# A change to a kernel

A Trainium2 kernel in Tile for eight cores. Each change is traced through the code before it is run; then its result is given, and at the end why.

## The inputs

From the reference program:

~~~python
kernel_name = 'mk_seq_postln_d1_jaxref_r4_01a5a1'
~~~

The reference program's inputs, by name, type and shape, before any split over the cores:

~~~text
L0_attn_x: bfloat16 [8, 512, 256]
L0_attn_Wkqv: bfloat16 [4, 256, 768]
L0_attn_Wm1: bfloat16 [4, 256, 512]
L0_attn_bm1: bfloat16 [4, 512]
L0_attn_Wm2: bfloat16 [4, 256, 256]
L0_attn_bm2: bfloat16 [4, 256]
L0_attn_gn_g: bfloat16 [4, 256]
L0_attn_gn_b: bfloat16 [4, 256]
L0_attn_Wf1: bfloat16 [4, 256, 512]
L0_attn_bf1: bfloat16 [4, 512]
L0_attn_Wf2: bfloat16 [4, 512, 256]
L0_attn_bf2: bfloat16 [4, 256]
L0_attn_ln_g: bfloat16 [4, 256]
L0_attn_ln_b: bfloat16 [4, 256]
L0_ffn_Wr: bfloat16 [256, 8]
L0_ffn_br: bfloat16 [8]
L0_ffn_W1: bfloat16 [8, 256, 1024]
L0_ffn_b1: bfloat16 [8, 1024]
L0_ffn_W2: bfloat16 [8, 1024, 256]
L0_ffn_b2: bfloat16 [8, 256]
~~~

## The kernel

This version passes the check below. Parts that the changes do not touch are left out, as marked.

~~~python
import numpy as np
import concourse.bass as bass
from concourse import mybir
BF = mybir.dt.bfloat16
F32 = mybir.dt.float32
HF = mybir.dt.float16
I32 = mybir.dt.int32
ALU = mybir.AluOpType
ACTF = mybir.ActivationFunctionType
AX = mybir.AxisListType
L, T, D = 4, 512, 256
E, F = 8, 1024
H = 256
QM, QA, QB, QK = 1597263007.0, -3.2380736180447443, 4.713306446460327, 6.127038652446029
QC = QK ** -0.5
def input_shard_spec():
    return {"L0_attn_x": (("core_a", "core_b", "hbm"), None, None)}
def kernel(tc, ins, outs):
    nc = tc.nc
    out = outs[0]
    PE, ACT, DVE, POOL, SP = nc.tensor, nc.scalar, nc.vector, nc.gpsimd, nc.sync
    x_in = ins["L0_attn_x"]
# ... lines 23 to 37 left out
    ):
        def psA(shape, dtype=F32):
            return psp.tile(shape, dtype, tag="pa", name="pa", bufs=4)
        def psB(shape, dtype=F32):
            return psp.tile(shape, dtype, tag="pb", name="pb", bufs=4)
        def rsqrt(vk, n):
            z, w, t, r = (small.tile([128, n], F32, name=f"rq{i}_{n}") for i in range(4))
            DVE.tensor_scalar(z[:].bitcast(I32), vk.bitcast(I32), -0.5, QM, op0=ALU.mult, op1=ALU.add)
            if n == 1:
                DVE.scalar_tensor_tensor(w[:], in0=z[:], scalar=z[:, 0:1], in1=vk, op0=ALU.mult, op1=ALU.mult)
            else:
                DVE.tensor_mul(w[:], z[:], z[:])
                DVE.tensor_mul(w[:], w[:], vk)
            DVE.scalar_tensor_tensor(t[:], in0=w[:], scalar=QA, in1=w[:], op0=ALU.add, op1=ALU.mult)
            i = DVE.scalar_tensor_tensor(r[:], in0=t[:], scalar=QB, in1=z[:], op0=ALU.add, op1=ALU.mult)
            return r, i
        def order(later, earlier):
            tc.add_manual_dep(later.ins, earlier.ins.name, mybir.DependencyInfo(mybir.DependencyClass.NoSync, mybir.DependencyReason.DATA), reason="order")
        pe_order = tc.manual_schedule(engines={mybir.EngineType.PE})
        identf = const.tile([128, 128], F32, name="identf")
        POOL.memset(identf[:], 1.0)
        POOL.affine_select(out=identf[:], in_=identf[:], compare_op=ALU.is_equal, fill=0.0, base=0, pattern=[[-1, 128]], channel_multiplier=1)
        ident = const.tile([128, 128], BF, name="ident")
        DVE.tensor_copy(ident[:], identf[:])
        identh = const.tile([128, 128], HF, name="identh")
        DVE.tensor_copy(identh[:], identf[:])
        mask2 = const.tile([128, H], F32, name="mask2")
# ... lines 65 to 67 left out
        epsc = const.tile([128, 2], F32, name="epsc")
        DVE.memset(epsc[:, 0:1], 0.0)
        DVE.memset(epsc[:, 1:2], 1e-5)
        ones = const.tile([128, 1], HF, name="ones")
        DVE.memset(ones[:], 1.0)
        onesp = const.tile([128, 128], F32, name="onesp")
        DVE.memset(onesp[:], 1.0 / 128.0)
        junk = const.tile([128, 512], BF, name="junk")
        DVE.memset(junk[:], 0.0)
        def warm(n, behind=None, pool=psA):
            p = pool([128, 512])
            for _ in range(n):
                i = PE.matmul(p[:], lhsT=junk[:, 0:128], rhs=junk[:], start=True, stop=True, skip_group_check=True)
                if behind is not None:
                    order(i, behind)
        x0N = const.tile([128, 4, D], BF, name="x0N")
        wsb = {}
        def loadw(name, key, l, cols, kc, eng=SP):
            t = wts.tile([128, kc, cols], BF, name=f"{key}_{l}")
            eng.dma_start(out=t[:], in_=ins["L0_attn_" + name][l].rearrange("(c p) n -> p c n", p=128))
            wsb[key, l] = t
# ... lines 89 to 93 left out
        rowsA = const.tile([80, 128], BF, name="rowsA")
# ... lines 95 to 107 left out
        rn = const.tile([128, 4], F32, name="rn")
        POOL.dma_start(out=rn[:], in_=rn_dram[:])
        lgr = const.tile([128, L, D], BF, name="lgr")
        lbr = const.tile([128, L, D], BF, name="lbr")
# ... lines 112 to 114 left out
        rowsB = const.tile([64, 128], BF, name="rowsB")
# ... lines 116 to 121 left out
        ktab = const.tile([128, 3, 2, 8], F32, name="ktab")
        br_bc = const.tile([128, E], BF, name="br_bc")
        wr_sb = const.tile([128, 2, E], BF, name="wr_sb")
        b2_sb = const.tile([E, D], BF, name="b2_sb")
# ... lines 126 to 131 left out
        for e in range(E):
            t = wts.tile([128, 2, F], BF, name=f"w1_{e}")
            SP.dma_start(out=t[:], in_=W1[e].rearrange("(c p) n -> p c n", p=128))
            w1_sb.append(t)
            t = wts.tile([128, F // 128, D], BF, name=f"w2_{e}")
# ... lines 137 to 141 left out
        x0T = [const.tile([128, 2, H], HF, name=f"x0T{h}") for h in range(2)]
# ... lines 143 to 148 left out
        cols = const.tile([128, 80], F32, name="cols")
        gbf = const.tile([128, 8], F32, name="gbf")
        bf2b = const.tile([128, 8], BF, name="bf2b")
        bm2b = const.tile([128, 8], BF, name="bm2b")
        gnc = const.tile([128, 8], F32, name="gnc")
        def columns():
            pb = psA([128, 128], BF)
            PE.transpose(pb[:, 0:80], rowsA[:], ident[0:80, 0:80])
            DVE.tensor_copy(cols[:], pb[:, 0:80])
            DVE.tensor_add(gbf[:], grp("L0_attn_gn_b"), grp("L0_attn_bf2"))
            DVE.tensor_copy(bf2b[:], grp("L0_attn_bf2"))
            DVE.tensor_copy(bm2b[:], grp("L0_attn_bm2"))
            DVE.tensor_scalar_mul(gnc[:], grp("L0_attn_gn_g"), QC)
        def col(n, l, c, per=2):
            i = off[n] + l * per + c
            return cols[:, i:i + 1]
        def grp(n, cnt=8):
            return cols[:, off[n]:off[n] + cnt]
        x0lb = [const.tile([128, 2, D], HF, name=f"x0lb{h}") for h in range(2)]
# ... lines 168 to 170 left out
        x1N = [const.tile([128, 2, D], HF, name=f"x1N{h}") for h in range(2)]
        def norm_stats(ps, behind=(None, None)):
            s6 = small.tile([128, 2, 6], F32, name="s6")
            m2 = small.tile([128, 2, 2], F32, name="m2")
            for t in range(2):
                i = DVE.bn_stats(s6[:, t, :], ps[t])
                if behind[t] is not None:
                    order(i, behind[t])
                DVE.bn_aggr(m2[:, t, :], s6[:, t, :])
            vk = small.tile([128, 2], F32, name="vk")
            DVE.tensor_scalar(vk[:], m2[:, :, 1], 1e-5, QK, op0=ALU.add, op1=ALU.mult)
            r, i = rsqrt(vk[:], 2)
            return m2, r, i
        x1T = [const.tile([128, 2, H], HF, name=f"x1T{h}") for h in range(2)]
        class Layer:
            def __init__(self, l, xT):
                self.l, self.xT = l, xT
                self.W, self.m1, self.m2, self.f1, self.f2 = (wsb[k, l] for k in ("kqv", "m1", "m2", "f1", "f2"))
                self.kT, self.qT, self.v, self.sd, self.rd, self.rvN, self.rvT, self.u, self.hgb, self.y, self.g, self.nat, self.x = ({} for _ in range(13))
                self.ft, self.ps, self.pm = {}, {}, {}
            def fold_turn(self, parts, pool):
                for i, key in parts:
                    p = pool([128, 2, D], BF)
                    for o in range(2):
                        for c in range(2):
                            PE.transpose(p[:, o, c * 128:(c + 1) * 128], self.W[:, c, i * D + o * 128:i * D + (o + 1) * 128], ident[:])
                    t = act.tile([128, 2, D], BF, name=f"fold{key}", bufs=1)
                    ACT.copy(t[:], p[:])
                    self.ft[key] = t
            def fold_qk(self):
                p = psB([128, 2, D])
                for d in range(2):
                    for o in range(2):
                        PE.matmul(p[:, d, :], lhsT=self.ft["q"][:, o, d * 128:(d + 1) * 128], rhs=self.ft["k"][:, o, :],
                                  start=(o == 0), stop=(o == 1), skip_group_check=True)
                self.A = act.tile([128, 2, D], HF, name="foldA", bufs=2)
                ACT.mul(self.A[:], p[:], 1.0 / 16.0)
            def fold_vm(self):
                ps = []
                for d in range(2):
                    p = psB([128, 2 * D])
                    for o in range(2):
                        PE.matmul(p[:], lhsT=self.ft["v"][:, o, d * 128:(d + 1) * 128], rhs=self.m1[:, o, :], start=(o == 0), stop=(o == 1))
                    ps.append(p)
                self.vm_psum = ps
            def fold_vm_copy(self, after):
                m1 = act.tile([128, 2, 2 * D], HF, name="foldM", bufs=1)
                for d in range(2):
                    order(DVE.tensor_copy(m1[:, d, :], self.vm_psum[d][:]), after)
                self.m1 = m1
            def query(self, h):
                p = psA([128, 2, H])
                for c in range(2):
                    for m in range(2):
                        PE.matmul(p[:, m, :], lhsT=self.A[:, c, m * 128:(m + 1) * 128], rhs=self.xT[h][:, c, :],
                                  start=(c == 0 and m == 0), stop=(c == 1), skip_group_check=True)
                self.qT[h] = act.tile([128, 2, H], HF, name=f"qT{h}", bufs=1)
                (ACT.copy if h else DVE.tensor_copy)(self.qT[h][:], p[:])
            def values(self, h):
                n = act.tile([128, 2, D], HF, name=f"v{h}", bufs=1)
                if h == 0:
                    for t in range(2):
                        POOL.tensor_mul(n[:, t, :], self.nat_in[h][:, t, :], lgr[:, self.l - 1, :])
                        self.v_done = POOL.tensor_add(n[:, t, :], n[:, t, :], lbr[:, self.l - 1, :])
                else:
                    DVE.tensor_mul(n[:], self.nat_in[h][:], lgr[:, self.l - 1:self.l, :].to_broadcast([128, 2, D]))
                    DVE.tensor_add(n[:], n[:], lbr[:, self.l - 1:self.l, :].to_broadcast([128, 2, D]))
                self.v[h] = n
            def kq(self, h):
                for dst, base, nm in ((self.kT, 0, "kT"), (self.qT, 256, "qT")):
                    p = psA([128, 2, H])
                    for m in range(2):
                        for c in range(2):
                            PE.matmul(p[:, m, :], lhsT=self.W[:, c, base + m * 128:base + (m + 1) * 128], rhs=self.xT[h][:, c, :],
                                      start=(c == 0), stop=(c == 1), skip_group_check=True)
                    dst[h] = act.tile([128, 2, H], HF, name=nm + str(h), bufs=1)
                    if base == 0:
                        ACT.copy(dst[h][:], p[:])
                    else:
                        DVE.tensor_scalar_mul(dst[h][:], p[:], 1.0 / 16.0)
            def residual(self, h):
                hg = act.tile([128, 2, H], HF, name=f"hgb{h}", bufs=1)
                for c in range(2):
                    i = POOL.tensor_scalar_add(hg[:, c, :], self.xT[h][:, c, :], gbf[:, self.l * 2 + c:self.l * 2 + c + 1])
                    if self.l:
                        order(i, self.v_done)
                self.hgb[h] = hg
            def diag(self, h):
                p = psA([128, 3, 128])
                for j in range(2):
                    for c in range(2):
                        PE.matmul(p[:, 0:3:2, :] if j == 0 else p[:, 1, :], lhsT=self.kT[h][:, c, j * 128:(j + 1) * 128], rhs=self.qT[h][:, c, j * 128:H],
                                  start=(c == 0), stop=(c == 1), skip_group_check=True)
                s = act.tile([128, 384], HF, name=f"sd{h}", bufs=1)
                DVE.tensor_mul(s[:, 0:H], p[:, 0:2, :].rearrange("p b i -> p (b i)"), mask2[:])
                ACT.copy(s[:, H:384], p[:, 2, :])
                self.sd[h] = s
            def cross(self):
                p = psA([128, 2, H])
                for j in range(2):
                    for c in range(2):
                        PE.matmul(p[:, j, :], lhsT=self.kT[0][:, c, j * 128:(j + 1) * 128], rhs=self.qT[1][:, c, :],
                                  start=(c == 0), stop=(c == 1), skip_group_check=True)
                self.so = act.tile([128, 2, H], HF, name="so", bufs=1)
                ACT.copy(self.so[:, 0, :], p[:, 0, :])
                DVE.tensor_copy(self.so[:, 1, :], p[:, 1, :])
            def vproj(self, h):
                p = psA([128, 2, D])
                for t in range(2):
                    for c in range(2):
                        PE.matmul(p[:, t, :], lhsT=self.xT[h][:, c, t * 128:(t + 1) * 128], rhs=self.W[:, c, 512:768],
                                  start=(c == 0), stop=(c == 1), skip_group_check=True)
                self.v[h] = act.tile([128, 2, D], HF, name=f"v{h}", bufs=1)
                ACT.copy(self.v[h][:], p[:])
            def blocks(self, h, i):
                own = [(self.v[h][:, 0, :], self.sd[h][:, i * H:i * H + 128])]
                if i == 1:
                    own.append((self.v[h][:, 1, :], self.sd[h][:, 128:H]))
                if h == 1:
                    own = [(self.v[0][:, j, :], self.so[:, j, i * 128:i * 128 + 128]) for j in range(2)] + own
                return own
            def denom(self, h):
                p = psB([128, 2])
                for i in range(2):
                    bl = self.blocks(h, i)
                    for k, (_, s) in enumerate(bl):
                        PE.matmul(p[:, i:i + 1], lhsT=s, rhs=ones[:], start=(k == 0), stop=(k == len(bl) - 1), skip_group_check=True)
                r = small.tile([128, 2], F32, name=f"rd{h}")
                DVE.tensor_reduce(out=r[:], in_=p[:].unsqueeze(2), axis=AX.X, op=ALU.add, apply_absolute_value=True)
                DVE.tensor_max(r[:], r[:], rn[:, 2 * h:2 * h + 2])
                DVE.reciprocal(r[:], r[:])
                self.rd[h] = r
            def mix(self, h):
                ps = [psA([128, D])[:] for _ in range(2)]
                n = act.tile([128, 2, D], HF, name=f"rvN{h}", bufs=1)
                for i in range(2):
                    bl = self.blocks(h, i)
                    for k, (v, s) in enumerate(bl):
                        PE.matmul(ps[i], lhsT=s, rhs=v, start=(k == 0), stop=(k == len(bl) - 1), skip_group_check=True)
                for i in range(2):
                    if i == 1:
                        ACT.mul(n[:, i, :], ps[i], self.rd[h][:, i:i + 1])
                    else:
                        DVE.tensor_scalar_mul(n[:, i, :], ps[i], self.rd[h][:, i:i + 1])
                self.rvN[h] = n
            def turn(self, h):
                p = psA([128, 2, H], HF)
                for c in range(2):
                    for t in range(2):
                        PE.transpose(p[:, c, t * 128:(t + 1) * 128], self.rvN[h][:, t, c * 128:(c + 1) * 128], identh[:])
                t = act.tile([128, 2, H], HF, name=f"rvT{h}", bufs=1)
                self.turned = DVE.tensor_copy(t[:], p[:])
                self.rvT[h] = t
            def gated(self, h):
                sg = act.tile([128, 2, H], HF, name=f"sg{h}", bufs=1)
                u = act.tile([128, 2, H], HF, name=f"uT{h}", bufs=1)
                for gate in (1, 0):
                    if gate and h == 0:
                        p = [psB([128, H])[:] for _ in range(2)]
                    else:
                        bank = psB([128, 2, H])
                        p = [bank[:, f, :] for f in range(2)]
                    for f in range(2):
# ... lines 334 to 342 left out
            def gate_mul(self, h):
                p, sg, u = self.gated_in
                for f in range(2):
                    i = DVE.scalar_tensor_tensor(u[:, f, :], in0=p[f], scalar=col("L0_attn_bm1", self.l, f, 4), in1=sg[:, f, :], op0=ALU.add, op1=ALU.mult)
                self.u[h] = u
            def pre_norm(self):
                self.pst = psA([128, 2])
                PE.matmul(self.pst[:], lhsT=onesp[:], rhs=epsc[:], start=True, stop=False)
                self.gall = small.tile([128, 4], F32, name="gall")
                POOL.tensor_copy(self.gall[:, 0:2], gnc[:, self.l * 2:self.l * 2 + 2])
            def proj_bias(self, h):
                if h == 1:
                    bank = psA([128, 2, H])
                    pm = [bank[:, m, :] for m in range(2)]
                else:
                    pm = [psA([128, H])[:] for m in range(2)]
                for m in range(2):
                    b = self.l * 2 + m
                    PE.matmul(pm[m], lhsT=ident[:], rhs=bm2b[:, b:b + 1].to_broadcast([128, H]), start=(m == 0 or h == 0), stop=False, skip_group_check=True)
                self.pm[h] = pm
                if h == 1:
                    self.bank = bank
            def proj(self, h):
                pm = self.pm[h]
                if h == 1:
                    self.st = small.tile([128, 3, 6], F32, name="st")
                for c in range(2):
                    for m in range(2):
                        PE.matmul(pm[m], lhsT=self.m2[:, c, m * 128:(m + 1) * 128], rhs=self.u[h][:, c, :],
                                  start=False, stop=(c == 1), skip_group_check=True)
                if h == 1:
                    DVE.bn_stats(self.st[:, 0, :], self.bank[:].rearrange("p m t -> p (m t)"))
                else:
                    for m in range(2):
                        DVE.bn_stats(self.st[:, 1 + m, :], pm[m])
                self.pm[h] = pm
            def ffn_bias(self):
                self.bfc = const.tile([128, 4], F32, name=f"bfc{self.l}")
                pb = psA([128, 4])
                for f in range(4):
                    for c in range(2):
                        PE.matmul(pb[:, f:f + 1], lhsT=self.f1[:, c, f * 128:(f + 1) * 128], rhs=bf2b[:, self.l * 2 + c:self.l * 2 + c + 1], start=(c == 0), stop=(c == 1), skip_group_check=True)
                o0 = off["L0_attn_bf1"] + self.l * 4
                DVE.tensor_sub(self.bfc[:], cols[:, o0:o0 + 4], pb[:])
            def ffn_pre(self):
                self.pre = [psB([128, 2, H]) for _ in range(2)]
                for c in range(2):
                    for f in range(4):
                        PE.matmul(self.pre[f // 2][:, f % 2, :], lhsT=self.f1[:, c, f * 128:(f + 1) * 128], rhs=self.hgb[0][:, c, :],
                                  start=(c == 0 and f % 2 == 0), stop=False, skip_group_check=True)
            def stats(self):
                mv = small.tile([128, 2], F32, name="mv")
                DVE.bn_aggr(mv[:], self.st[:].rearrange("p a b -> p (a b)"))
                DVE.scalar_tensor_tensor(mv[:, 1:2], in0=mv[:, 0:1], scalar=mv[:, 0:1], in1=mv[:, 1:2], op0=ALU.mult, op1=ALU.add)
                PE.matmul(self.pst[:], lhsT=onesp[:], rhs=mv[:], start=False, stop=True)
            def norm(self):
                mu, ex = self.pst[:, 0:1], self.pst[:, 1:2]
                nv, z, w, t = (small.tile([128, 1], F32, name=f"gn{i}") for i in range(4))
                zz, gr = (small.tile([128, 4], F32, name=f"gz{i}") for i in range(2))
                ga = self.gall
                DVE.tensor_scalar(nv[:], mu, mu, ex, op0=ALU.mult, op1=ALU.subtract)
                DVE.tensor_scalar(ga[:, 2:4], ga[:, 0:2], mu, -1.0, op0=ALU.mult, op1=ALU.mult)
                DVE.tensor_scalar(z[:].bitcast(I32), nv[:].bitcast(I32), -0.5, QM - 2.0 ** 30, op0=ALU.mult, op1=ALU.add)
                DVE.scalar_tensor_tensor(w[:], in0=z[:], scalar=z[:, 0:1], in1=nv[:], op0=ALU.mult, op1=ALU.mult)
                DVE.tensor_scalar_mul(zz[:], ga[:], z[:, 0:1])
                DVE.scalar_tensor_tensor(t[:], in0=w[:], scalar=-QA, in1=w[:], op0=ALU.add, op1=ALU.mult)
                DVE.scalar_tensor_tensor(gr[:], in0=t[:].to_broadcast([128, 4]), scalar=QB, in1=zz[:], op0=ALU.add, op1=ALU.mult)
                yn = {h: act.tile([128, 2, H], HF, name=f"yn{h}", bufs=1) for h in range(2)}
                self.y = {h: act.tile([128, 2, H], HF, name=f"yT{h}", bufs=1) for h in range(2)}
                for h in range(2):
                    DVE.tensor_scalar(yn[h][:, 0, :], self.pm[h][0], gr[:, 0:1], gr[:, 2:3], op0=ALU.mult, op1=ALU.add)
                    ACT.activation(yn[h][:, 1, :], self.pm[h][1], ACTF.Identity, bias=gr[:, 3:4], scale=gr[:, 1:2])
                for m in range(2):
                    i = DVE.tensor_add(self.y[1][:, m, :], yn[1][:, m, :], self.hgb[1][:, m, :])
                self.normed = DVE.tensor_add(self.y[0][:], yn[0][:], self.hgb[0][:])
                order(self.normed, i)
                self.yn = yn
            def ffn_in(self, h):
                g = act.tile([128, 4, H], BF, name=f"gT{h}", tag="g2k", bufs=4)
                ps = self.pre if h == 0 else [psA([128, 2, H]) for _ in range(2)]
                y = self.yn[0] if h == 0 else self.y[1]
                steps = [(c, f) for c in range(2) for f in range(4)] if h == 0 else [(c, f) for f in range(4) for c in range(2)]
                for c, f in steps:
                    PE.matmul(ps[f // 2][:, f % 2, :], lhsT=self.f1[:, c, f * 128:(f + 1) * 128], rhs=y[:, c, :],
                              start=(h == 1 and c == 0 and f % 2 == 0), stop=(c == 1), skip_group_check=True)
                for f in range(4):
                    self.gelu = ACT.activation(g[:, f, :], ps[f // 2][:, f % 2, :], ACTF.Gelu, bias=self.bfc[:, f:f + 1])
                self.g[h] = g
            def ffn_out(self, h):
                ps = []
                for t in range(2):
                    p = psB([128, D])
                    ts = slice(t * 128, (t + 1) * 128)
                    for c in range(2):
                        PE.matmul(p[:, c * 128:(c + 1) * 128], lhsT=self.y[h][:, c, ts], rhs=identh[:], start=(c == 0), stop=False, skip_group_check=True)
                    for k in range(4):
                        PE.matmul(p[:], lhsT=self.g[h][:, k, ts], rhs=self.f2[:, k, :], start=False, stop=(k == 3), skip_group_check=True)
                    ps.append(p[:])
                self.ps[h] = ps
            def layer_norm_all(self):
                s6 = small.tile([128, 4, 6], F32, name="s6a")
                m2 = small.tile([128, 4, 2], F32, name="m2a")
                vk = small.tile([128, 4], F32, name="vka")
                qc = {h: act.tile([128, 2, D], HF, name=f"qc{h}", bufs=1) for h in range(2)}
                rs = []
                for i in range(4):
                    ps = self.ps[i // 2][i % 2]
                    DVE.bn_stats(s6[:, i, :], ps)
                    DVE.bn_aggr(m2[:, i, :], s6[:, i, :])
                    ACT.activation(qc[i // 2][:, i % 2, :], ps, ACTF.Identity, bias=m2[:, i, 0:1], scale=-1.0)
                    if i > 1:
                        a = 0 if i == 2 else 3
                        DVE.tensor_scalar(vk[:, a:i + 1], m2[:, a:i + 1, 1], 1e-5, QK, op0=ALU.add, op1=ALU.mult)
                        r, _ = rsqrt(vk[:, a:i + 1], i + 1 - a)
                        rs += [r[:, j:j + 1] for j in range(i + 1 - a)]
                for h in (1, 0):
                    nat = act.tile([128, 2, D], HF, name=f"xh{h}", bufs=1)
                    for t in range(2):
                        DVE.tensor_scalar(nat[:, t, :], qc[h][:, t, :], rs[2 * h + t], -1.0, op0=ALU.mult, op1=ALU.mult)
                    self.nat[h] = nat
            def layer_norm(self, h):
                ps = self.ps[h]
                m2, rs, i = norm_stats(ps, (self.first, self.first) if h else (None, None))
                nat = act.tile([128, 2, D], HF, name=f"xh{h}", bufs=1)
                nb = small.tile([128, 1], F32, name="nb")
                DVE.scalar_tensor_tensor(nb[:], in0=m2[:, 1, 0:1], scalar=-1.0, in1=rs[:, 1:2], op0=ALU.mult, op1=ALU.mult)
                ACT.activation(nat[:, 1, :], ps[1], ACTF.Identity, bias=nb[:, 0:1], scale=rs[:, 1:2])
                self.first = DVE.tensor_scalar(nat[:, 0, :], ps[0], m2[:, 0, 0:1], rs[:, 0:1], op0=ALU.subtract, op1=ALU.mult)
                if self.l == L - 1:
                    DVE.tensor_mul(nat[:], nat[:], lg3.unsqueeze(1).to_broadcast([128, 2, D]))
                    DVE.tensor_add(nat[:], nat[:], x0lb[h][:])
                    m2, rs, _ = norm_stats([nat[:, t, :] for t in range(2)])
                    for t in range(2):
                        i = DVE.tensor_scalar(x1N[h][:, t, :], nat[:, t, :], m2[:, t, 0:1], rs[:, t:t + 1], op0=ALU.subtract, op1=ALU.mult)
                    nat = x1N[h]
                    self.first = i
                self.nat[h] = nat
            def out(self, h):
                x = act.tile([128, 2, H], HF, name=f"xT{h}") if self.l < L - 1 else x1T[h]
                for c in range(2):
                    pt = psA([128, H], HF)
                    for t in range(2):
                        PE.transpose(pt[:, t * 128:(t + 1) * 128], self.nat[h][:, t, c * 128:(c + 1) * 128], identh[:])
                    if self.l == L - 1:
                        (ACT.copy if c else DVE.tensor_copy)(x[:, c, :], pt[:])
                    elif c:
                        ACT.activation(x[:, c, :], pt[:], ACTF.Identity, bias=col("L0_attn_ln_b", self.l, c), scale=col("L0_attn_ln_g", self.l, c))
                    else:
                        DVE.tensor_scalar(x[:, c, :], pt[:], col("L0_attn_ln_g", self.l, c), col("L0_attn_ln_b", self.l, c), op0=ALU.mult, op1=ALU.add)
                self.x[h] = x
        prev = None
        for l in range(L):
            if l == 0:
                layers = [Layer(i, dict(enumerate(x0T))) for i in range(L)]
                y = layers[0]
                warm(4)
                y.kq(0)
                y.kq(1)
                y.vproj(0)
                y.diag(1)
                y.cross()
                y.vproj(1)
            else:
                y = layers[l]
                prev.out(1)
                prev.out(0)
                y.xT, y.nat_in = prev.x, prev.nat
                for h in range(2):
                    y.kT[h] = y.xT[h]
                y.query(1)
                y.values(0)
                y.query(0)
                y.values(1)
                y.diag(1)
                y.cross()
            y.diag(0)
            y.denom(1)
            y.mix(1)
            y.denom(0)
            y.mix(0)
# ... lines 523 to 525 left out
            for h in range(2):
                y.residual(h)
            nxt = layers[l + 1] if l < L - 1 else None
            if l == 0:
                nxt.fold_turn([(1, "q")], psA)
            y.turn(1)
            y.turn(0)
            if l == 0:
                nxt.fold_turn([(0, "k")], psB)
            y.proj_bias(1)
            y.gated(1)
# ... lines 537 to 540 left out
            y.proj_bias(0)
            y.pre_norm()
            y.proj(0)
            y.ffn_pre()
            order(ACT.preload_act_table(ACTF.Gelu), y.silu)
            if nxt:
                nxt.fold_turn([(2, "v")], psB)
            else:
                warm(4, pool=psB)
            y.stats()
            if l == 0:
                nxt.fold_qk()
            if nxt:
                nxt.fold_vm()
            if l + 2 < L:
                layers[l + 2].fold_turn([(1, "q"), (0, "k")], psB)
            warm(2 if nxt else 6, pool=psB)
            y.norm()
            if nxt:
                nxt.fold_vm_copy(y.normed)
            y.ffn_in(0)
            y.ffn_in(1)
            if l < L - 1:
                order(ACT.preload_act_table(ACTF.Silu), y.gelu)
                y.ffn_out(0)
                y.ffn_out(1)
                y.layer_norm_all()
                nxt.ffn_bias()
                if l + 2 < L:
                    layers[l + 2].fold_qk()
                    warm(6)
                else:
                    warm(8)
            else:
                y.ffn_out(0)
                y.layer_norm(0)
                y.ffn_out(1)
                y.layer_norm(1)
                warm(14)
                y.out(0)
            prev = y
        pb = psA([128, 128], BF)
        PE.transpose(pb[:, 0:64], rowsB[:], ident[0:64, 0:64])
        b1c = const.tile([128, 64], F32, name="b1c")
        DVE.tensor_copy(b1c[:], pb[:, 0:64])
        wrh = const.tile([128, 2, E], BF, name="wrh")
        POOL.tensor_scalar_mul(wrh[:], wr_sb[:], 0.5)
        brh = const.tile([128, 2, E], F32, name="brh")
        POOL.tensor_scalar_mul(brh[:], br_bc[:].unsqueeze(1).to_broadcast([128, 2, E]), 0.5)
        gate = [const.tile([128, 2, E], F32, name=f"gate{h}") for h in range(2)]
        acc = [const.tile([128, 2, D], F32, name=f"acc{h}") for h in range(2)]
        def router(h):
            S = [128, 2, E]
            p = psA(S)
            for t in range(2):
                for c in range(2):
                    PE.matmul(p[:, t, :], lhsT=x1T[h][:, c, t * 128:(t + 1) * 128], rhs=wrh[:, c, :], start=(c == 0), stop=(c == 1), skip_group_check=True)
            X = small.tile([128, 2, 2, E], F32, name="rX", bufs=2)
            DVE.tensor_add(X[:, 0], p[:], brh[:])
            for t in range(2):
                DVE.max(X[:, 1, t, :], X[:, 0, t, :])
            mx = small.tile([128, 2], F32, name="rmx", bufs=2)
            DVE.tensor_copy(mx[:], X[:, 1, :, 0])
            C = small.tile([128, 2, 2, E], F32, name="rC", bufs=2)
# ... lines 605 to 608 left out
            PS = small.tile([128, 2, 2, E], F32, name="rP", bufs=2)
# ... lines 610 to 612 left out
            mean = small.tile(S, F32, name="rmean", bufs=2)
            DVE.tensor_mul(mean[:], PS[:, 0], ktab[:, 0])
            a = small.tile(S, F32, name="ra", bufs=2)
            DVE.scalar_tensor_tensor(a[:], in0=PS[:, 1], scalar=1.0, in1=ktab[:, 1], op0=ALU.subtract, op1=ALU.mult)
            dl = small.tile(S, F32, name="rdl", bufs=2)
# ... lines 618 to 623 left out
            tau = small.tile(S, F32, name="rtau", bufs=2)
            DVE.tensor_sub(tau[:], mean[:], dl[:])
            ok = small.tile(S, F32, name="rok", bufs=2)
            DVE.tensor_tensor(ok[:], tau[:], X[:, 1], op=ALU.is_le)
            DVE.scalar_tensor_tensor(tau[:], in0=tau[:], scalar=1.0, in1=ok[:], op0=ALU.add, op1=ALU.mult)
            taus = small.tile([128, 2], F32, name="rtaus", bufs=2)
            DVE.reduce_max(taus[:], tau[:], axis=AX.X)
            pr = small.tile(S, F32, name="rpr", bufs=2)
            DVE.scalar_tensor_tensor(pr[:], in0=X[:, 0], scalar=1.0, in1=taus[:].unsqueeze(2).to_broadcast(S), op0=ALU.add, op1=ALU.subtract)
            DVE.scalar_tensor_tensor(pr[:], in0=pr[:], scalar=0.0, in1=pr[:], op0=ALU.max, op1=ALU.mult)
            sm = small.tile([128, 2], F32, name="rsm", bufs=2)
# ... lines 635 to 638 left out
            gb = small.tile(S, BF, name="rgb", bufs=2)
            DVE.tensor_copy(gb[:], gate[h][:])
            return gb
        def acc_start(h, gb):
            pt = psA([E, H], BF)
            for t in range(2):
                PE.transpose(pt[:, t * 128:(t + 1) * 128], gb[:, t, :], ident[:])
            gt = small.tile([E, H], BF, name="rgt", bufs=2)
            DVE.tensor_copy(gt[:], pt[:])
            p = psA([128, 2, D])
            for t in range(2):
                PE.matmul(p[:, t, :], lhsT=gt[:, t * 128:(t + 1) * 128], rhs=b2_sb[:], start=True, stop=True, skip_group_check=True)
            DVE.tensor_add(acc[h][:], p[:], x1N[h][:])
        def hidden(e, h, t0, n):
            hT = act.tile([128, F // 128, n], BF, name=f"hT{n}", tag="h4k" if n == 256 else "g2k", bufs=2 if n == 256 else 4)
# ... lines 654 to 669 left out
        def mix_mm(e, h, t0, n, hT):
            k = n // 128
            p = psB([128, k, D])
            for t in range(k):
                for f in range(F // 128):
                    PE.matmul(p[:, t, :], lhsT=hT[:, f, t * 128:(t + 1) * 128], rhs=w2_sb[e][:, f, :],
                              start=(f == 0), stop=(f == 7), skip_group_check=True)
            return p
        def mix_add(e, h, t0, n, p):
            for t in range(n // 128):
                tt = t0 // 128 + t
                DVE.scalar_tensor_tensor(acc[h][:, tt, :], in0=p[:, t, :], scalar=gate[h][:, tt, e:e + 1], in1=acc[h][:, tt, :], op0=ALU.mult, op1=ALU.add)
        groups = [(0, 0, 256), (1, 0, 128), (1, 128, 128)]
        seq = [(g, e) for g in range(3) for e in range(E)]
        every0 = const.tile([128, 8, 2 * D], BF, name="every0")
        def finish(g):
# ... lines 686 to 688 left out
            mine = small.tile([128, k, D], BF, name=f"mine{g}", bufs=1)
            s6 = small.tile([128, k, 6], F32, name=f"fs{k}")
            m2 = small.tile([128, k, 2], F32, name=f"fm{k}")
# ... lines 692 to 694 left out
            vk = small.tile([128, k], F32, name=f"fv{k}")
# ... lines 696 to 699 left out
            ev = every0 if g == 0 else act.tile([128, 8, D], BF, name=f"every{g}", tag="h4k", bufs=2)
# ... lines 701 to 734 left out
~~~

## The check

Each version is built for the chip and then run in the instruction-level simulator with its race detector on. The run must end, and the outputs must be finite and agree with the reference within bounds. A version can fail by a data race, a semaphore race, a deadlock, NaN or inf, wrong values, a read of memory that it has not written, or a refusal by the build. The simulator fills memory that was never written with NaN and refuses most reads of bytes that still belong to an earlier tile. Tile gives a tile its slot at its first write; tiles of one tag take their slots in the order in which the code first writes them, while other ready work may be reordered; a deadlock over slots is found when the kernel is built. The race detector takes semaphore waits and drains, with what follows from them, as order. Queue order serves between TensorE's matmuls and transposes, except in the row-tile case below; on another engine it does not order a compute instruction's write after an earlier compute instruction's read, whatever the distance. It also counts as data races, when nothing orders them, two engines on one PSUM bank and 32-partition quadrant, reads included; two matmuls from different row tiles of one tiling mode into one bank and quadrant; and two Pool instructions in which different Q7 cores both read or both write the same 16 partitions, the cores being counted from each operand's start partition. A wait on an engine's compute instruction covers its earlier compute instructions. Most reads of SBUF or PSUM bytes last written under another tensor's name are refused, padding included.

## Change 1, to the kernel above

~~~diff
--- before.py
+++ after.py
@@ -187,7 +187,7 @@
                 self.l, self.xT = l, xT
                 self.W, self.m1, self.m2, self.f1, self.f2 = (wsb[k, l] for k in ("kqv", "m1", "m2", "f1", "f2"))
                 self.kT, self.qT, self.v, self.sd, self.rd, self.rvN, self.rvT, self.u, self.hgb, self.y, self.g, self.nat, self.x = ({} for _ in range(13))
-                self.ft, self.ps, self.pm = {}, {}, {}
+                self.ft, self.ps, self.pm, self.sb, self.pre = {}, {}, {}, {}, []
             def fold_turn(self, parts, pool):
                 for i, key in parts:
                     p = pool([128, 2, D], BF)
@@ -219,13 +219,17 @@
                     order(DVE.tensor_copy(m1[:, d, :], self.vm_psum[d][:]), after)
                 self.m1 = m1
             def query(self, h):
-                p = psA([128, 2, H])
+                p = [psA([128, H])[:] for _ in range(2)]
                 for c in range(2):
                     for m in range(2):
-                        PE.matmul(p[:, m, :], lhsT=self.A[:, c, m * 128:(m + 1) * 128], rhs=self.xT[h][:, c, :],
-                                  start=(c == 0 and m == 0), stop=(c == 1), skip_group_check=True)
+                        PE.matmul(p[m], lhsT=self.A[:, c, m * 128:(m + 1) * 128], rhs=self.xT[h][:, c, :],
+                                  start=(c == 0), stop=(c == 1), skip_group_check=True)
                 self.qT[h] = act.tile([128, 2, H], HF, name=f"qT{h}", bufs=1)
-                (ACT.copy if h else DVE.tensor_copy)(self.qT[h][:], p[:])
+                ACT.copy(self.qT[h][:, 0, :], p[0])
+                if h:
+                    self.queried = DVE.tensor_copy(self.qT[h][:, 1, :], p[1])
+                else:
+                    ACT.copy(self.qT[h][:, 1, :], p[1])
             def values(self, h):
                 n = act.tile([128, 2, D], HF, name=f"v{h}", bufs=1)
                 if h == 0:
@@ -233,7 +237,7 @@
                         POOL.tensor_mul(n[:, t, :], self.nat_in[h][:, t, :], lgr[:, self.l - 1, :])
                         self.v_done = POOL.tensor_add(n[:, t, :], n[:, t, :], lbr[:, self.l - 1, :])
                 else:
-                    DVE.tensor_mul(n[:], self.nat_in[h][:], lgr[:, self.l - 1:self.l, :].to_broadcast([128, 2, D]))
+                    order(DVE.tensor_mul(n[:], self.nat_in[h][:], lgr[:, self.l - 1:self.l, :].to_broadcast([128, 2, D])), self.after_x)
                     DVE.tensor_add(n[:], n[:], lbr[:, self.l - 1:self.l, :].to_broadcast([128, 2, D]))
                 self.v[h] = n
             def kq(self, h):
@@ -255,25 +259,34 @@
                     if self.l:
                         order(i, self.v_done)
                 self.hgb[h] = hg
+            def score(self, out, hk, j, hq, a, b):
+                for c in range(2):
+                    PE.matmul(out, lhsT=self.kT[hk][:, c, j * 128:(j + 1) * 128], rhs=self.qT[hq][:, c, a:b],
+                              start=(c == 0), stop=(c == 1), skip_group_check=True)
             def diag(self, h):
-                p = psA([128, 3, 128])
+                p = psA([128, H])
                 for j in range(2):
-                    for c in range(2):
-                        PE.matmul(p[:, 0:3:2, :] if j == 0 else p[:, 1, :], lhsT=self.kT[h][:, c, j * 128:(j + 1) * 128], rhs=self.qT[h][:, c, j * 128:H],
-                                  start=(c == 0), stop=(c == 1), skip_group_check=True)
-                s = act.tile([128, 384], HF, name=f"sd{h}", bufs=1)
-                DVE.tensor_mul(s[:, 0:H], p[:, 0:2, :].rearrange("p b i -> p (b i)"), mask2[:])
-                ACT.copy(s[:, H:384], p[:, 2, :])
-                self.sd[h] = s
-            def cross(self):
-                p = psA([128, 2, H])
-                for j in range(2):
-                    for c in range(2):
-                        PE.matmul(p[:, j, :], lhsT=self.kT[0][:, c, j * 128:(j + 1) * 128], rhs=self.qT[1][:, c, :],
-                                  start=(c == 0), stop=(c == 1), skip_group_check=True)
-                self.so = act.tile([128, 2, H], HF, name="so", bufs=1)
-                ACT.copy(self.so[:, 0, :], p[:, 0, :])
-                DVE.tensor_copy(self.so[:, 1, :], p[:, 1, :])
+                    self.score(p[:, j * 128:(j + 1) * 128], h, j, h, j * 128, (j + 1) * 128)
+                self.sd[h] = act.tile([128, H], HF, name=f"sd{h}", bufs=1)
+                DVE.tensor_mul(self.sd[h][:], p[:], mask2[:])
+            def below(self, h):
+                if h == 0:
+                    p = psB([128, 128])
+                    self.score(p[:], 0, 0, 0, 128, H)
+                    self.sb[0] = act.tile([128, 128], HF, name="sb0", bufs=1)
+                    ACT.copy(self.sb[0][:], p[:])
+                else:
+                    p = psA([128, 384])
+                    self.score(p[:, 0:H], 0, 0, 1, 0, H)
+                    self.score(p[:, H:384], 1, 0, 1, 128, H)
+                    t = act.tile([128, 384], HF, name="sb1", bufs=1)
+                    ACT.copy(t[:], p[:])
+                    p = psA([128, H])
+                    self.score(p[:], 0, 1, 1, 0, H)
+                    u = act.tile([128, H], HF, name="so", bufs=1)
+                    DVE.tensor_copy(u[:], p[:])
+                    self.sb[1] = t[:, H:384]
+                    self.so = [t, u]
             def vproj(self, h):
                 p = psA([128, 2, D])
                 for t in range(2):
@@ -283,11 +296,11 @@
                 self.v[h] = act.tile([128, 2, D], HF, name=f"v{h}", bufs=1)
                 ACT.copy(self.v[h][:], p[:])
             def blocks(self, h, i):
-                own = [(self.v[h][:, 0, :], self.sd[h][:, i * H:i * H + 128])]
+                own = [(self.v[h][:, i, :], self.sd[h][:, i * 128:(i + 1) * 128])]
                 if i == 1:
-                    own.append((self.v[h][:, 1, :], self.sd[h][:, 128:H]))
+                    own.append((self.v[h][:, 0, :], self.sb[h]))
                 if h == 1:
-                    own = [(self.v[0][:, j, :], self.so[:, j, i * 128:i * 128 + 128]) for j in range(2)] + own
+                    own += [(self.v[0][:, j, :], self.so[j][:, i * 128:(i + 1) * 128]) for j in range(2)]
                 return own
             def denom(self, h):
                 p = psB([128, 2])
@@ -384,12 +397,14 @@
                         PE.matmul(pb[:, f:f + 1], lhsT=self.f1[:, c, f * 128:(f + 1) * 128], rhs=bf2b[:, self.l * 2 + c:self.l * 2 + c + 1], start=(c == 0), stop=(c == 1), skip_group_check=True)
                 o0 = off["L0_attn_bf1"] + self.l * 4
                 DVE.tensor_sub(self.bfc[:], cols[:, o0:o0 + 4], pb[:])
-            def ffn_pre(self):
-                self.pre = [psB([128, 2, H]) for _ in range(2)]
+            def ffn_pre(self, i):
+                p = psB([128, 2, H])
                 for c in range(2):
-                    for f in range(4):
-                        PE.matmul(self.pre[f // 2][:, f % 2, :], lhsT=self.f1[:, c, f * 128:(f + 1) * 128], rhs=self.hgb[0][:, c, :],
-                                  start=(c == 0 and f % 2 == 0), stop=False, skip_group_check=True)
+                    for f in range(2):
+                        o0 = (2 * i + f) * 128
+                        PE.matmul(p[:, f, :], lhsT=self.f1[:, c, o0:o0 + 128], rhs=self.hgb[0][:, c, :],
+                                  start=(c == 0 and f == 0), stop=False, skip_group_check=True)
+                self.pre.append(p)
             def stats(self):
                 mv = small.tile([128, 2], F32, name="mv")
                 DVE.bn_aggr(mv[:], self.st[:].rearrange("p a b -> p (a b)"))
@@ -401,21 +416,20 @@
                 zz, gr = (small.tile([128, 4], F32, name=f"gz{i}") for i in range(2))
                 ga = self.gall
                 DVE.tensor_scalar(nv[:], mu, mu, ex, op0=ALU.mult, op1=ALU.subtract)
-                DVE.tensor_scalar(ga[:, 2:4], ga[:, 0:2], mu, -1.0, op0=ALU.mult, op1=ALU.mult)
-                DVE.tensor_scalar(z[:].bitcast(I32), nv[:].bitcast(I32), -0.5, QM - 2.0 ** 30, op0=ALU.mult, op1=ALU.add)
-                DVE.scalar_tensor_tensor(w[:], in0=z[:], scalar=z[:, 0:1], in1=nv[:], op0=ALU.mult, op1=ALU.mult)
-                DVE.tensor_scalar_mul(zz[:], ga[:], z[:, 0:1])
+                i = DVE.tensor_scalar(z[:].bitcast(I32), nv[:].bitcast(I32), -0.5, QM - 2.0 ** 30, op0=ALU.mult, op1=ALU.add)
+                order(DVE.tensor_scalar(ga[:, 2:4], ga[:, 0:2], mu, -1.0, op0=ALU.mult, op1=ALU.mult), i)
+                i = DVE.scalar_tensor_tensor(w[:], in0=z[:], scalar=z[:, 0:1], in1=nv[:], op0=ALU.mult, op1=ALU.mult)
+                order(DVE.tensor_mul(zz[:], ga[:], z[:].to_broadcast([128, 4])), i)
                 DVE.scalar_tensor_tensor(t[:], in0=w[:], scalar=-QA, in1=w[:], op0=ALU.add, op1=ALU.mult)
                 DVE.scalar_tensor_tensor(gr[:], in0=t[:].to_broadcast([128, 4]), scalar=QB, in1=zz[:], op0=ALU.add, op1=ALU.mult)
                 yn = {h: act.tile([128, 2, H], HF, name=f"yn{h}", bufs=1) for h in range(2)}
                 self.y = {h: act.tile([128, 2, H], HF, name=f"yT{h}", bufs=1) for h in range(2)}
-                for h in range(2):
-                    DVE.tensor_scalar(yn[h][:, 0, :], self.pm[h][0], gr[:, 0:1], gr[:, 2:3], op0=ALU.mult, op1=ALU.add)
-                    ACT.activation(yn[h][:, 1, :], self.pm[h][1], ACTF.Identity, bias=gr[:, 3:4], scale=gr[:, 1:2])
+                DVE.tensor_scalar(yn[0][:, 0, :], self.pm[0][0], gr[:, 0:1], gr[:, 2:3], op0=ALU.mult, op1=ALU.add)
+                for h, m in ((0, 1), (1, 0), (1, 1)):
+                    ACT.activation(yn[h][:, m, :], self.pm[h][m], ACTF.Identity, bias=gr[:, 2 + m:3 + m], scale=gr[:, m:m + 1])
                 for m in range(2):
-                    i = DVE.tensor_add(self.y[1][:, m, :], yn[1][:, m, :], self.hgb[1][:, m, :])
-                self.normed = DVE.tensor_add(self.y[0][:], yn[0][:], self.hgb[0][:])
-                order(self.normed, i)
+                    self.normed = DVE.tensor_add(self.y[1][:, m, :], yn[1][:, m, :], self.hgb[1][:, m, :])
+                DVE.tensor_add(self.y[0][:], yn[0][:], self.hgb[0][:])
                 self.yn = yn
             def ffn_in(self, h):
                 g = act.tile([128, 4, H], BF, name=f"gT{h}", tag="g2k", bufs=4)
@@ -453,12 +467,17 @@
                     if i > 1:
                         a = 0 if i == 2 else 3
                         DVE.tensor_scalar(vk[:, a:i + 1], m2[:, a:i + 1, 1], 1e-5, QK, op0=ALU.add, op1=ALU.mult)
-                        r, _ = rsqrt(vk[:, a:i + 1], i + 1 - a)
+                        r, r_end = rsqrt(vk[:, a:i + 1], i + 1 - a)
                         rs += [r[:, j:j + 1] for j in range(i + 1 - a)]
+                last = r_end
                 for h in (1, 0):
                     nat = act.tile([128, 2, D], HF, name=f"xh{h}", bufs=1)
                     for t in range(2):
-                        DVE.tensor_scalar(nat[:, t, :], qc[h][:, t, :], rs[2 * h + t], -1.0, op0=ALU.mult, op1=ALU.mult)
+                        i = DVE.tensor_scalar(nat[:, t, :], qc[h][:, t, :], rs[2 * h + t], -1.0, op0=ALU.mult, op1=ALU.mult)
+                        if (h, t) != (1, 1):
+                            order(i, last)
+                        if h:
+                            last = i
                     self.nat[h] = nat
             def layer_norm(self, h):
                 ps = self.ps[h]
@@ -488,7 +507,7 @@
                     elif c:
                         ACT.activation(x[:, c, :], pt[:], ACTF.Identity, bias=col("L0_attn_ln_b", self.l, c), scale=col("L0_attn_ln_g", self.l, c))
                     else:
-                        DVE.tensor_scalar(x[:, c, :], pt[:], col("L0_attn_ln_g", self.l, c), col("L0_attn_ln_b", self.l, c), op0=ALU.mult, op1=ALU.add)
+                        self.turned_x = DVE.tensor_scalar(x[:, c, :], pt[:], col("L0_attn_ln_g", self.l, c), col("L0_attn_ln_b", self.l, c), op0=ALU.mult, op1=ALU.add)
                 self.x[h] = x
         prev = None
         for l in range(L):
@@ -500,13 +519,13 @@
                 y.kq(1)
                 y.vproj(0)
                 y.diag(1)
-                y.cross()
+                y.below(1)
                 y.vproj(1)
             else:
                 y = layers[l]
                 prev.out(1)
                 prev.out(0)
-                y.xT, y.nat_in = prev.x, prev.nat
+                y.xT, y.nat_in, y.after_x = prev.x, prev.nat, prev.turned_x
                 for h in range(2):
                     y.kT[h] = y.xT[h]
                 y.query(1)
@@ -514,8 +533,9 @@
                 y.query(0)
                 y.values(1)
                 y.diag(1)
-                y.cross()
+                y.below(1)
             y.diag(0)
+            y.below(0)
             y.denom(1)
             y.mix(1)
             y.denom(0)
@@ -541,20 +561,20 @@
             y.proj_bias(0)
             y.pre_norm()
             y.proj(0)
-            y.ffn_pre()
             order(ACT.preload_act_table(ACTF.Gelu), y.silu)
             if nxt:
                 nxt.fold_turn([(2, "v")], psB)
-            else:
-                warm(4, pool=psB)
+            if l + 2 < L:
+                layers[l + 2].fold_turn([(1, "q"), (0, "k")], psB)
+            y.ffn_pre(0)
             y.stats()
+            y.ffn_pre(1)
             if l == 0:
                 nxt.fold_qk()
             if nxt:
                 nxt.fold_vm()
-            if l + 2 < L:
-                layers[l + 2].fold_turn([(1, "q"), (0, "k")], psB)
-            warm(2 if nxt else 6, pool=psB)
+            else:
+                warm(4, pool=psB)
             y.norm()
             if nxt:
                 nxt.fold_vm_copy(y.normed)
~~~

### Trace

1. The hunks in order.
 - `__init__`: adds `self.sb` and `self.pre`.
 - `query`: two one-row psA tiles instead of one, with new copy engines.
 - `values(1)`: an order edge on `after_x`.
 - `diag`/`cross` become `score`/`diag`/`below`: tags sd0, sd1, sb0, sb1, so; psA, plus one psB.
 - `blocks`: new indices and summation order.
 - `ffn_pre(i)`: one psB tile per call.
 - `norm`: reordered operations, `zz` as a `tensor_mul`, more activations on ACT, and `normed` moved.
 - `layer_norm_all`: order edges.
 - `out`: `turned_x`.
 - The layer loop: `below` calls; `layers[l + 2].fold_turn` moved ahead of `ffn_pre`, `stats` and `nxt.fold_qk`; the warm calls changed.

2. `query`. Each `p[m]` has its own bank, with `start=(c == 0)` and `stop=(c == 1)`. For c=0 both m start, each clearing only its own bank; for c=1 both accumulate. The earlier form used one start for two regions of a bank, and that need is gone. For h=1, ACT reads p[0] and DVE reads p[1], which are different banks. Four psA slots hold both queries. Each tile is freed by a copy that needs no later TensorE work.

3. `diag`. Does `mask2` still fit? Formerly block 0 was kT block 0 with qT columns 0..127, and block 1 was kT block 1 with qT columns 128..255. Now `p[:, j * 128:(j + 1) * 128]` takes `score(..., h, j, h, j * 128, (j + 1) * 128)`, so the columns match. The group for j=1 starts after the group for j=0 has stopped. Its start clears the bank's bits but not its data, as the Trainium skill's PSUM page says, so j=0's finished result stays.

4. `below(1)`. `t` holds kT0 block 0 against all of qT1 in 0..255, and kT1 block 0 against qT1 128..255 in 256..383. That is 384 fp32 in one bank, 1536 bytes. `u` holds kT0 block 1 against qT1. In `blocks(1, 1)` the terms are v1[1] with sd 128..255, v1[0] with t[256:384], v0[0] with t[128:256] and v0[1] with u[128:256]. All four pairs are the causal ones. For i=0 the terms are v1[0] with sd 0..127, v0[0] with t[0:128] and v0[1] with u[0:128]. The values are right, and each operand is written before `denom` and `mix`.

5. `self.sb[0]` is stored as the tile itself, while `self.sb[1]` is a slice. `blocks(0, 1)` hands the former to `lhsT=s`. Does the builder take a tile without `[:]`? The printed lines neither show nor exclude it, so this stays an open risk and not a finding.

6. `norm`. `gr` columns 0,1 are scales and 2,3 biases. `bias=gr[:, 2 + m:3 + m], scale=gr[:, m:m + 1]` agrees for all three pairs (0,1), (1,0) and (1,1). `pm[1][0]` and `pm[1][1]` share a bank, and now ACT reads both. `pm[0][0]` goes to DVE from its own bank. `tensor_mul(zz, ga, z.to_broadcast)` has three SBUF operands on DVE. It reads all of `ga`, and the order edges run from earlier to later instructions in code. `normed` precedes the y0 add, and `fold_vm_copy` waits only for `normed`, so there is no cycle there.

7. `layer_norm_all`. At i=2, `rsqrt` covers columns 0..2; at i=3 it covers column 3. `last = r_end` is the rsqrt of i=3. The pair (1,1) depends on it by data; (1,0) comes after it by edge and sets `last`; then (1,1) sets `last`, and both of h=0 follow. The chain is acyclic. `after_x` is `prev.turned_x`, set by `prev.out(0)` at c=0 before `values(1)`, so the name exists.

8. Now the moved `fold_turn`, at l=0. The tile is `t = act.tile([128, 2, D], BF, name=f"fold{key}", bufs=1)`, so foldq has one slot and foldk has one slot across layers. Earlier in l=0, `nxt.fold_turn([(1, "q")], psA)` and `nxt.fold_turn([(0, "k")], psB)` write layer 1's foldq and foldk. Their readers are the matmuls of `nxt.fold_qk()`: `lhsT=self.ft["q"]...`, `rhs=self.ft["k"]...`. The slots are released only after those matmuls.

9. New order at l=0: fold_turn v of layer 1; `layers[2].fold_turn([(1, "q"), (0, "k")], psB)`; `ffn_pre(0)`; `stats`; `ffn_pre(1)`; `nxt.fold_qk()`. Layer 2's `ACT.copy(t[:], p[:])` for q is the first write of the second foldq tile, so it waits for layer 1's `fold_qk`. The k copy waits likewise. Does that wait close into a cycle, or does PE simply run on to `fold_qk`?

10. Count psB, `bufs=4`. Earlier tiles, and fold v's tile, are freed by their own readers (foldv is fresh at l=0). Then:
 - slot 1: layer 2 q transposes, freed by the blocked q copy;
 - slot 2: layer 2 k transposes, freed by the blocked k copy;
 - slot 3: `ffn_pre(0)`, kept in `self.pre`, with `stop=False`;
 - slot 4: `ffn_pre(1)`, kept likewise.
 `fold_qk` then does `p = psB([128, 2, D])`, a fifth tile. Slots 3 and 4 are freed only by the Gelu activations of `ffn_in(0)`, whose matmuls come after `fold_qk` and `fold_vm` in code. Slots 1 and 2 are freed only by copies that need `fold_qk`.

11. Could PE take `ffn_in(0)` first and so free slots 3 and 4? `tc.manual_schedule(engines={mybir.EngineType.PE})` fixes PE's order as written, and `ffn_in(0)` follows `fold_qk`. Could the foldq copy go without waiting? One slot, with layer 1's reads still to come, forbids it. Could the fold_qk tile come before the pre tiles? Tiles of tag pb are first written in code order, so it could not.

12. The preceding code put `nxt.fold_qk()` before the layer 2 `fold_turn`. Then psB held two pre tiles plus the fold_qk tile, and foldq was already read when layer 2's copy came, so this cycle did not exist. At l=1 `layers[2].fold_qk` has run at the end of l=0, so the same block there would be free. Only l=0 closes the ring, and l=0 is always met.

13. The other end of the loop: at l=3 `warm(4, pool=psB)` takes one slot beside the two pre tiles, which fits. `fold_vm` holds two slots beside the two pre tiles, exactly four, and `fold_vm_copy` needs no later PE work.

14. Weighing. The slot ring of steps 9 to 11 holds on every schedule: fold_qk needs a psB slot, the slots wait on copies into foldq/foldk, and those wait on fold_qk. It would be found when the kernel is built. The bare tile of step 5 is only a possible earlier refusal. The left-out lines of `gated` use psB before this point and are not relied on. The forecast is a deadlock over slots.

Verdict before the run: it deadlocks (chance of passing: 4 in 100).

### Result

The version deadlocked.

~~~text
concourse.bass_interp.DeadlockException: Deadlock detected!
Tile foldq_505 (needed by I-506, InstTensorCopy from kernel.py::198) is waiting for a slot of tag 'foldq' (without tag= or offset=, a tile's tag is its name) of pool 'act' (bufs=1); all of that tag's slots are held by foldq_413.
Tile foldk_512 (needed by I-513, InstTensorCopy from kernel.py::198) is waiting for a slot of tag 'foldk' (without tag= or offset=, a tile's tag is its name) of pool 'act' (bufs=1); all of that tag's slots are held by foldk_434.
Tile pb_528 (needed by I-529, InstMatmult from kernel.py::204) is waiting for a slot of tag 'pb' (without tag= or offset=, a tile's tag is its name) of pool 'ps' (bufs=4); all of that tag's slots are held by pb_500, pb_507, pb_514, pb_523.
If the tiles on a line above must be live at the same time, raise bufs= for their tag or give some of them another tag.
Core 0, ins I-530, InstMatmult from kernel.py::204 deadlocked waiting for instruction I-529, InstMatmult from kernel.py::204 to start in instruction I-530
Core 0, ins I-531, InstMatmult from kernel.py::204 deadlocked waiting for instruction I-530, InstMatmult from kernel.py::204 to start in instruction I-531
Core 0, ins I-534, InstActivation from kernel.py::207 deadlocked waiting for instruction I-530, InstMatmult from kernel.py::204 to complete in instruction I-534
Core 0, ins I-534, InstActivation from kernel.py::207 deadlocked waiting for instruction I-532, InstMatmult from kernel.py::204 to complete in instruction I-534
Core 0, ins I-536, InstMatmult from kernel.py::213 deadlocked waiting for instruction I-532, InstMatmult from kernel.py::204 to start in instruction I-536
Core 0, ins I-536, InstMatmult from kernel.py::213 deadlocked waiting for instruction I-529, InstMatmult from kernel.py::204 to start in instruction I-536
Core 0, ins I-537, InstMatmult from kernel.py::213 deadlocked waiting for instruction I-536, InstMatmult from kernel.py::213 to start in instruction I-537
[cut]
~~~

## Trying a fix

Steps 8 to 11 found this ring. Copies I-506 and I-513 await foldq_413 and foldk_434, whose remaining readers are layer 1's `fold_qk`; its first matmul I-529 wants pb_528, while pb_500, pb_507, pb_514 and pb_523 stay held. `nxt.fold_qk()` must precede layer 2's turns.

~~~diff
--- before.py
+++ after.py
@@ -565,4 +565,6 @@
             if nxt:
                 nxt.fold_turn([(2, "v")], psB)
+            if l == 0:
+                nxt.fold_qk()
             if l + 2 < L:
                 layers[l + 2].fold_turn([(1, "q"), (0, "k")], psB)
@@ -570,6 +572,4 @@
             y.stats()
             y.ffn_pre(1)
-            if l == 0:
-                nxt.fold_qk()
             if nxt:
                 nxt.fold_vm()
~~~

With `fold_qk` first, its psB tile drains through `ACT.mul`, layer 1's foldq and foldk are read, and layer 2's copies can free both turn banks. Two `pre` tiles and two `fold_vm` tiles then fill psB exactly; `fold_vm_copy` waits on `normed`, which needs only earlier TensorE work. `foldA` has two slots for two layers. The bare `self.sb[0]` and the left-out lines remain risks, but small ones, since the build reached slot scheduling past `denom`. Chance of passing: 88 in 100.

The patched version passed the check.

The run confirms that the patch cures the ring. It was not run on a chip. "`nxt.fold_qk()` must precede layer 2's turns" is too strong: with one foldq and one foldk slot, a place before `ffn_pre(1)` leaves `fold_qk` the fourth psB slot. The patch gives up only layer 1's `fold_qk` matmuls as TensorE work between `stats` and `norm`; the earlier turns stay. The printed code shows no second place to mend.

## Why change 1 failed

The deciding rule is that a slot stays taken until its tile's last reader has run. That `act` gives foldq and foldk one slot each and `pb` has four comes from the code and the message. Before the change, `nxt.fold_qk()` stood ahead of layer 2's `fold_turn` at l=0. It found a psB slot beside the two `pre` tiles, and its reads freed both fold slots before layer 2's copies needed them.

On a chip. The build stops while the instructions are being ordered, so no program exists and nothing reaches a chip.

The trace in hindsight. The forecast was right, and steps 9 to 11 decided it.

Step 6 is inexact in one place: `fold_vm_copy` does not wait only for `normed`. Its copies read `self.vm_psum`, so they also wait for the matmuls of `fold_vm`, which stand behind the blocked `fold_qk` in the failing version. The forecast did not rest on it.

Step 5 left the bare `self.sb[0]` open. The patched version leaves it as it was and passed, so that doubt is settled: the builder takes it. Step 10 said of earlier psB tiles that they "are freed by their own readers", which rested partly on the left-out lines of `gated`; the message's list of four holders bears it out.

To carry over. When a block that writes a tag whose slots are all taken is moved ahead of the readers that would free one, count the slots of every other tag those readers still need at that point, with TensorE held to code order.
